# A change to a kernel

A Trainium2 kernel in raw Bass. Each change is traced through the code before it is run; then its result is given, and at the end why.

## The inputs

From the reference program:

~~~python
kernel_name = 'mk_adj_ffn_d1_adj_r2_8a59fe'
~~~

The reference program's inputs, by name, type and shape:

~~~text
x: float32 [8, 2048, 128]
adj: float32 [2048, 2048]
L0_gnn_W: float32 [128, 128]
L0_ffn_router_w: float32 [8, 128]
L0_ffn_w1: float32 [8, 128, 128]
L0_ffn_b1: float32 [8, 128]
L0_ffn_w2: float32 [8, 128, 128]
L0_ffn_b2: float32 [8, 128]
~~~

## The kernel

This version passes the check below. Parts that the changes do not touch are left out, as marked.

~~~python
import concourse.bass as bass
from concourse import mybir
from contextlib import ExitStack
FP32 = mybir.dt.float32
FP32R = mybir.dt.float32r
ALU = mybir.AluOpType
ACT = mybir.ActivationFunctionType
AX = mybir.AxisListType
P = 128
class Plan:
    pass
def wait(eng, semaphore, n):
    if not isinstance(n, int) or n > 0:
        eng.wait_ge(semaphore, n)
def block(m, k):
    return 16 * k + m if k < 8 else 16 * m + k - 120
def gnn_moe_kernel(nc, x, adj, gnn_w, router_w, w1, b1, w2, b2, out):
    B, N, D = x.shape
    E = router_w.shape[0]
    MB = N // P
    CW = 512
    Q = CW // P
    U = 2 * MB
    v = Plan()
    v.x, v.adj, v.gnn_w, v.router_w, v.w1, v.b1, v.w2, v.b2, v.out = x, adj, gnn_w, router_w, w1, b1, w2, b2, out
    v.B, v.N, v.D, v.E, v.MB, v.CW, v.Q, v.U = B, N, D, E, MB, CW, Q, U
    v.EPS = 1e-5
    assert D == P and MB == 16 and B == 2 * Q and E == 8
    v.s_dram = nc.dram_tensor("s_scratch", (MB, P, 2, MB, P), FP32, kind="Internal").ap()
# ... lines 30 to 35 stand in the diff
    with ctx:
        limit = nc.sbuf_usable_end
        cursor = [nc.sbuf_base]
        def sb(name, shape, dt, at=None):
            c = cursor if at is None else at
            size = 4
            for n in shape[1:]:
                size *= n
            c[0] = (c[0] + 63) // 64 * 64
            t = nc.alloc_sbuf_tensor_at(name, shape, dt, offset=c[0])
            c[0] += size
            return t
        def sem(name):
            return ctx.enter_context(nc.semaphore(name))
        v.banks = [ctx.enter_context(nc.psum_tensor(f"bank{i}", [P, 512], FP32)) for i in range(8)]
        v.ident = sb("ident", [P, P], FP32)
        v.one_col = sb("one_col", [P, 1], FP32)
        v.neg_half = sb("neg_half", [P, MB], FP32)
        v.rev_iota = sb("rev_iota", [P, MB, E], FP32)
        v.gnn_w_sb = sb("gnn_w_sb", [P, P], FP32)
# ... lines 56 to 79 left out
        for i, start in enumerate((y0_at, misc, stage_at[1])):
# ... lines 81 to 99 left out
        v.x_var = sb("x_var", [P, U, Q], FP32, at)
        v.x_rstd = sb("x_rstd", [P, U, Q], FP32, at)
# ... lines 102 to 109 left out
        v.z_t = sb("z_t", [P, CW], FP32, at)
        v.z_hl = sb("z_hl", [P, 2, CW], FP32R, at)
# ... lines 112 to 115 left out
        T = v.T = 4 * Q
        v.logits = sb("logits", [P, T, E], FP32, at)
        assert at[0] <= setup_at[0], at
        at = [at[0]]
        v.same = sb("same", [P, T, E], FP32, at)
        v.key = sb("key", [P, T, E], FP32, at)
        v.is_1st = sb("is_1st", [P, T, E], FP32, at)
        v.others = sb("others", [P, T, E], FP32, at)
        v.is_2nd = sb("is_2nd", [P, T, E], FP32, at)
        v.shifted = sb("shifted", [P, T, E], FP32, at)
        v.expo = sb("expo", [P, T, E], FP32, at)
        v.picked = sb("picked", [P, T, E], FP32, at)
        v.top = sb("top", [P, T], FP32, at)
        v.top_key = sb("top_key", [P, T], FP32, at)
# ... lines 130 to 132 left out
        v.inv_top = sb("inv_top", [P, T], FP32, at)
        v.gate_parts = sb("gate_parts", [P, T, 32], FP32, at)
        assert at[0] <= setup_at[0], (at, setup_at)
        at = [late]
        v.gate_x = sb("gate_x", [P, T, 32], FP32, at)
# ... lines 138 to 150 left out
        v.o_t = sb("o_t", [P, CW], FP32, at)
# ... lines 152 to 188 left out
def project_program(nc, sem, v):
    Q, CW, MB = v.Q, v.CW, v.MB
    ps_x, ps_p = v.banks[4], [v.banks[5] if k % 2 or k >= v.MB else v.banks[3] for k in range(v.U)]
# ... lines 192 to 210 left out
    def slot(k):
        return k % 4 if k < MB else k % 2
    def loads_until(k):
        return 16 * (k // 4 + 1) if k < MB else 16 * (MB // 4 + (k - MB) // 2 + 1)
    def load(sp, k):
        h, m = place(k)
        free = k - 3 if k < MB else k - 1
        wait(sp, xt_turned, free)
        wait(sp, x_mv_done, free)
        sp.dma_start(v.x_raw[slot(k)][:, :, :], v.x_units[h, m]).then_inc(x_in[slot(k)], 16)
    def average_w(pe):
        pe.matmul(ps_p[1][:, 0:P], v.mean_of[:, :], v.gnn_w_sb[:, :], start=True, stop=True).then_inc(w_mean_done, 1)
    def centre_w(dve):
        dve.wait_ge(w_mean_done, 1)
        dve.tensor_tensor(out=v.gnn_w_sb[:, :], in0=v.gnn_w_sb[:, :], in1=ps_p[1][:, 0:P],
                          op=ALU.subtract).then_inc(w_centred, 1)
    def statistics(dve, k):
        raw = v.x_raw[slot(k)]
        dve.wait_ge(x_in[slot(k)], loads_until(k))
# ... lines 230 to 236 left out
        dve.tensor_reduce(out=v.x_var[:, k, :], in_=v.x_mv[:, :, 1:3], axis=AX.X, op=ALU.add).then_inc(x_var_done, 1)
# ... lines 238 to 243 left out
    def scale_kept(pool, k):
# ... lines 245 to 248 left out
        pool.tensor_tensor(out=hw, in0=hw, in1=v.x_rstd[:, k, :, None].to_broadcast([P, Q, P]),
                           op=ALU.mult).then_inc(hw_scaled, 1)
    def wait_scaled(eng, k):
        eng.wait_ge(hw_scaled, min(k + 1, KEPT_RAW))
        if k >= KEPT_RAW:
            eng.wait_ge(hw_kept, k + 1)
    def scale_by_d(pool, k):
        _, m = place(k)
        pool.wait_ge(x_rstd_done, k + 1)
        pool.tensor_scalar(v.y_scale[:, m, :], v.x_rstd[:, k, :], v.d_inv[:, m:m + 1], None,
                           ALU.mult).then_inc(y_scale_done, 1)
    def turn_x(pe, k):
        pe.wait_ge(x_in[slot(k)], loads_until(k))
        wait(pe, xt_copied, k)
        for q in range(Q):
            last = pe.transpose(ps_x[:, q * P:(q + 1) * P], v.x_raw[slot(k)][:, q, :], v.ident[:, :])
        last.then_inc(xt_turned, 1)
    def copy_x(act, k):
        act.wait_ge(xt_turned, k + 1)
        wait(act, hw_done, k - 1)
        act.activation(v.x_t[k % 2][:, :], ps_x[:, :], ACT.Copy).then_inc(xt_copied, 1)
    def project(pe, k):
# ... lines 271 to 273 left out
        elif k < MB:
            wait(pe, hw_kept, k - 1)
# ... lines 276 to 283 left out
    def keep(act, k):
        _, m = place(k)
        act.wait_ge(hw_done, k + 1)
        if k < KEPT_RAW:
            act.activation(v.hw0[:, m, :], ps_p[k][:, :], ACT.Copy).then_inc(hw_kept, 1)
# ... lines 289 to 294 left out
    def scale(dve, k):
# ... lines 296 to 302 left out
        dve.tensor_tensor(out=v.y1_whole[m][:, :].rearrange("p (q f) -> p q f", f=P),
                          in0=ps_p[k][:, :].rearrange("p (q f) -> p q f", f=P),
                          in1=v.y_scale[:, m, :, None].to_broadcast([P, Q, P]), op=ALU.mult).then_inc(y1_made, 1)
    def high(act, k):
        _, m = place(k)
        act.wait_ge(y1_made, m + 1)
        act.activation(v.y1[m][:, 0, :], v.y1_whole[m][:, :], ACT.Copy).then_inc(y1_hi_done, 1)
    def low(dve, k):
        _, m = place(k)
        dve.wait_ge(y1_hi_done, m + 1)
        dve.tensor_tensor(out=v.y1[m][:, 1, :], in0=v.y1_whole[m][:, :],
                          in1=v.y1[m][:, 0, :].bitcast(FP32), op=ALU.subtract).then_inc(y1_lo_done, 1)
# ... lines 315 to 318 left out
def stage_program(nc, sem, v):
    MB, Q = v.MB, v.Q
# ... lines 321 to 340 left out
    def diagonal(dve, u):
# ... lines 342 to 344 left out
        dve.scalar_tensor_tensor(out=v.s_tri[:, b, :], in0=v.ident[:, :], scalar=v.deg_neg[:, n:n + 1],
                                 in1=v.s_tri[:, b, :], op0=ALU.mult, op1=ALU.add).then_inc(diag_done, 1)
    def high_direct(act, u):
# ... lines 348 to 351 left out
        wait(act, st.acc_done, u - 1)
        wait(act, st.stage_out[u % 2], 16 * (u // 2))
        act.activation(v.stage[u % 2][:, 0, n:MB, :], direct(u), ACT.Copy).then_inc(hi_made, 1)
    def low_direct(dve, u):
        n = column(u)
        dve.wait_ge(hi_made, st.ops_before[u] + 1)
        dve.tensor_tensor(out=v.stage[u % 2][:, 1, n:MB, :], in0=direct(u),
                          in1=v.stage[u % 2][:, 0, n:MB, :].bitcast(FP32), op=ALU.subtract).then_inc(lo_made, 1)
# ... lines 360 to 367 left out
    def high_group(act, u, g):
# ... lines 369 to 371 left out
        act.activation(v.stage[u % 2][:, 0, a:b, :].rearrange("p m f -> p (m f)"), ps_t[G % 2][:, 0:(b - a) * P],
                       ACT.Copy).then_inc(hi_made, 1)
    def low_group(dve, u, g):
# ... lines 375 to 377 left out
        dve.tensor_tensor(out=v.stage[u % 2][:, 1, a:b, :].rearrange("p m f -> p (m f)"),
                          in0=ps_t[G % 2][:, 0:(b - a) * P],
                          in1=v.stage[u % 2][:, 0, a:b, :].rearrange("p m f -> p (m f)").bitcast(FP32),
                          op=ALU.subtract).then_inc(lo_made, 1)
# ... lines 382 to 384 left out
def setup_stage(nc, sem, v):
    E, MB, CW, Q, N = v.E, v.MB, v.CW, v.Q, v.N
# ... lines 387 to 404 left out
    SET = [r % 3 if r < 8 else 3 + (r - 8) % 6 for r in range(MB)]
# ... lines 406 to 410 left out
    STEPS = 5
# ... lines 412 to 427 left out
    v.deg_steps_until = lambda n: STEPS * part_of(n) + 5
    v.deg_steps = STEPS * len(PARTS)
# ... lines 430 to 437 left out
    def sync(sp):
        for r, j in enumerate(ROWS):
# ... lines 440 to 448 left out
    def gpsimd(pool):
# ... lines 450 to 454 left out
        for e in range(E):
            pool.memset(v.rev_iota[:, :, e:e + 1], float(E - e)).then_inc(consts_made, 1)
# ... lines 457 to 459 left out
        def add_columns(j):
            pool.wait_ge(relued, until_row(j))
            wait(pool, col_added, 14 - j)
            for a, b in ((0, min(j, 8)), (8, j)):
                if b > a:
# ... lines 465 to 467 left out
                    else:
                        last = pool.tensor_tensor(out=into, in0=into, in1=row, op=ALU.add)
            last.then_inc(col_added, 1)
        def root(p):
            a, b = PARTS[p]
            pool.wait_ge(deg_step, STEPS * p + 4)
            pool.tensor_tensor(out=v.d_inv[:, a:b], in0=v.deg_safe[:, a:b], in1=v.neg_half[:, a:b],
                               op=ALU.pow).then_inc(d_ready, 1)
        for r, j in enumerate(ROWS):
# ... lines 477 to 490 left out
    def scalar(act):
# ... lines 492 to 508 left out
        for r, j in enumerate(ROWS):
# ... lines 510 to 535 left out
    def tensor(pe):
        pe.wait_ge(consts_made, 6 + E)
        def turn(r, j, g):
            n = first_group[r] + g
            s = SET[r]
            if g == 0:
                same = [i for i in range(r + 1) if SET[i] == s]
                pe.wait_ge(low_in[s], 16 * len(same))
                if j:
                    pe.wait_ge(up_in[s], 16 * len([i for i in same if ROWS[i]]))
# ... lines 546 to 570 left out
        for r, j in enumerate(ROWS):
# ... lines 572 to 590 left out
    def vector(dve):
# ... lines 592 to 594 left out
        def add(r, j, g):
# ... lines 596 to 599 left out
            dve.tensor_tensor(out=row_part(j, a, b),
                              in0=ps_a[n % 3][:, 0:(b - a) * P].rearrange("p (a f) -> p a f", f=P),
                              in1=low[s][:, a * P:b * P].rearrange("p (a f) -> p a f", f=P),
                              op=ALU.add).then_inc(summed, 1)
        def degrees(p):
            a, b = PARTS[p]
            first = STEPS * p
            dve.wait_ge(relued, until_row(a))
            dve.tensor_reduce(out=v.deg_row[:, a:b], in_=v.deg_low[:, a:b, :], axis=AX.X, op=ALU.add).then_inc(deg_step, 1)
            dve.wait_ge(deg_step, first + 1)
            dve.wait_ge(col_done, MB - a)
            dve.tensor_tensor(out=v.deg_raw[:, a:b], in0=ps_d[p][:, a:b], in1=v.deg_row[:, a:b], op=ALU.add).then_inc(deg_step, 1)
            dve.wait_ge(deg_step, first + 2)
            dve.tensor_scalar(v.deg_none[:, a:b], v.deg_raw[:, a:b], 0.0, None, ALU.is_le).then_inc(deg_step, 1)
            dve.wait_ge(deg_step, first + 3)
            dve.scalar_tensor_tensor(out=v.deg_safe[:, a:b], in0=v.deg_raw[:, a:b], scalar=0.5, in1=v.deg_none[:, a:b],
                                     op0=ALU.mult, op1=ALU.add).then_inc(deg_step, 1)
            dve.wait_ge(deg_step, first + 4)
            dve.tensor_scalar(v.deg_neg[:, a:b], v.deg_safe[:, a:b], -2.0, None, ALU.mult).then_inc(deg_step, 1)
        def outward():
            dve.wait_ge(d_ready, len(PARTS))
            dve.tensor_scalar(v.d_out[:, :], v.d_inv[:, :], -0.5, None, ALU.mult).then_inc(d_out_made, 1)
        def y_low(m):
            dve.wait_ge(y_hi_done, MB - m)
            dve.scalar_tensor_tensor(out=v.y0_lo[:, m, :], in0=v.hw0[:, m, :], scalar=v.d_inv[:, m:m + 1],
                                     in1=v.y0_hi[:, m, :].bitcast(FP32), op0=ALU.mult,
                                     op1=ALU.subtract).then_inc(y_lo_done, 1)
        pr.centre_w(dve)
        for r, j in enumerate(ROWS):
            for k in jobs(r):
                pr.statistics(dve, k)
            for g in range(n_groups(j)):
                add(r, j, g)
# ... lines 633 to 660 left out
def graph_stage(nc, sem, v):
    B, E, MB, CW, Q, U, T = v.B, v.E, v.MB, v.CW, v.Q, v.U, v.T
# ... lines 663 to 669 left out
    x1_done = sem("x1_done")
    mv_done = sem("mv_done")
    var_done = sem("var_done")
    rstd_done = sem("rstd_done")
    z_done = sem("z_done")
    res_done = sem("res_done")
    zt_done = sem("zt_done")
    z_t_done = sem("z_t_done")
    z_hi_done = sem("z_hi_done")
    z_lo_done = sem("z_lo_done")
    logits_done = sem("logits_done")
    logits_copied = sem("logits_copied")
    route_step = sem("route_step")
    shift_done = sem("shift_done")
    exp_done = sem("exp_done")
    gate_done = sem("gate_done")
    gate_turned = sem("gate_turned")
    pad_made = sem("pad_made")
    res_out = [sem(f"res_out{h}") for h in range(2)]
    z_out = [sem(f"z_out{h}") for h in range(2)]
# ... lines 690 to 698 stand in the diff
        return u // MB
    def node_block(u):
        return MB - 1 - u if u < MB else u - MB
    def unit(u):
# ... lines 703 to 715 stand in the diff
        elif u > 0:
            eng.wait_ge(sems[0], 16 * u)
    def sync(sp):
        def store_stage(u):
            sp.wait_ge(st.lo_made, st.ops_before[u + 1])
            sp.dma_start(v.s_dram[node_block(u)], v.stage[u % 2][:, :, :, :].bitcast(FP32)).then_inc(st.stage_out[u % 2], 16)
        def load_stage(n):
            s = (n + 1) % 2
            sp.wait_ge(acc_done, MB + n - 1)
            if n == 2:
                for i in range(2):
                    sp.wait_ge(st.stage_out[i], 16 * 7)
            sp.dma_start(v.stage[s][:, :, :, :].bitcast(FP32), v.s_dram[n]).then_inc(stage_in[s], 16)
        def load_x(u):
            wait(sp, x1_done, u)
            sp.dma_start(v.x_res[:, :, :], v.x_units[half(u), node_block(u)]).then_inc(x_res_in, 16)
        def store_unit(u):
            sp.wait_ge(res_done, u + 1)
            sp.dma_start(v.res_dram[unit(u)], v.res[:, :, :].rearrange("p q f -> p (q f)")).then_inc(res_out[half(u)], 16)
            sp.wait_ge(z_hi_done, u + 1)
            sp.wait_ge(z_lo_done, u + 1)
            sp.dma_start(v.z_dram[unit(u)], v.z_hl[:, :, :].bitcast(FP32)).then_inc(z_out[half(u)], 16)
        v.store_unit, v.store_gates = store_unit, store_gates
        sp.wait_ge(v.summed, v.all_groups)
        for u in range(U):
            if MB < u + 1 < U and node_block(u + 1) >= 2:
# ... lines 742 to 752 left out
            if u >= 7 and u % 4 == 3:
                store_gates(sp, (u - 7) // 4)
            if u == U - 2:
# ... lines 756 to 758 left out
    def tensor(pe):
        def turn_z(u):
            pe.wait_ge(z_done, u + 1)
            wait(pe, z_t_done, u)
# ... lines 763 to 765 left out
        def route(u):
            pe.wait_ge(z_t_done, u + 1)
            wait(pe, logits_copied, u)
            for q in range(Q):
                last = pe.matmul(ps_r[:, q * E:(q + 1) * E], v.z_t[:, q * P:(q + 1) * P], v.rwt_sb[:, :],
                                 start=True, stop=True)
            last.then_inc(logits_done, 1)
        def between(u, i):
# ... lines 774 to 787 left out
            if i == 12:
                if u:
                    turn_z(u - 1)
                for g in groups[2:4] if u else ():
                    st.turn_group(pe, u + 1, g)
            if u and i == 15:
                route(u - 1)
        pe.wait_ge(v.relued, v.all_groups)
        for u in range(U):
            h = half(u)
            if h == 0:
                s = u % 2
                pe.wait_ge(st.lo_made, st.ops_before[u + 1])
                order = range(MB - 1, -1, -1)
            else:
                s = (u + 1) % 2
                if node_block(u) >= 2:
                    pe.wait_ge(stage_in[s], 16 * (node_block(u) // 2))
                order = range(MB)
            wait(pe, evicted, u - 1)
            out = acc[u % 2]
            for i, m in enumerate(order):
                if u == 0:
                    pe.wait_ge(v.y_lo_done, MB - m)
                if u == MB:
                    pe.wait_ge(pr.y1_lo_done, m + 1)
                y_hi, y_lo = (v.y0_hi[:, m, :], v.y0_lo[:, m, :]) if h == 0 else (v.y1[m][:, 0, :], v.y1[m][:, 1, :])
                s_hi, s_lo = v.stage[s][:, 0, m, :], v.stage[s][:, 1, m, :]
                pe.matmul(out[:, :], s_hi, y_hi, start=(i == 0), stop=False)
                pe.matmul(out[:, :], s_hi, y_lo, start=False, stop=False)
                last = pe.matmul(out[:, :], s_lo, y_hi, start=False, stop=(i == MB - 1))
# ... lines 819 to 825 stand in the diff
            wait(act, res_done, u)
            n = node_block(u)
            act.activation(v.x1[:, :, :].rearrange("p q f -> p (q f)"), acc[u % 2][:, :], ACT.Relu,
                           scale=v.d_out[:, n:n + 1]).then_inc(evicted, 1)
        def copy_z(u):
            act.wait_ge(zt_done, u + 1)
            wait(act, logits_done, u)
            wait(act, z_lo_done, u)
# ... lines 834 to 840 stand in the diff
        def store_last(u):
            act.wait_ge(res_done, u + 1)
            act.dma_start(v.res_dram[unit(u)], v.res[:, :, :].rearrange("p q f -> p (q f)")).then_inc(res_out[1], 16)
            act.wait_ge(z_hi_done, u + 1)
            act.wait_ge(z_lo_done, u + 1)
            act.dma_start(v.z_dram[unit(u)], v.z_hl[:, :, :].bitcast(FP32)).then_inc(z_out[1], 16)
        act.wait_ge(v.d_out_made, 1)
        for u in range(U):
            ahead = u + 1 < MB
            ks = jobs(u)
            if u:
                evict(u - 1)
            if ahead and u:
                st.high_direct(act, u + 1)
            for g in range(4):
                if ks and g < 2:
                    pr.copy_x(act, ks[g])
                if ks and g >= 2:
                    pr.high(act, ks[g - 2])
                if u and ahead and g < st.n_groups(u + 1):
                    st.high_group(act, u + 1, g)
            if u:
                copy_z(u - 1)
            if u >= 5 and u % 4 == 1:
                exps((u - 5) // 4)
# ... lines 866 to 872 stand in the diff
            pool.tensor_tensor(out=v.rstd[:, :], in0=v.var_eps[:, :], in1=v.neg_half[:, 0:Q],
                               op=ALU.pow).then_inc(rstd_done, 1)
            pool.wait_ge(rstd_done, u + 1)
            wait(pool, zt_done, u)
            for q in range(Q):
                last = pool.tensor_scalar(v.z[:, q, :], v.x1[:, q, :], v.mv[:, q, 0:1], v.rstd[:, q:q + 1],
                                          ALU.subtract, ALU.mult)
            last.then_inc(z_done, 1)
            pool.wait_ge(z_done, u + 1)
            landed(pool, res_out, u)
            pool.tensor_tensor(out=v.res[:, :, :], in0=v.x1[:, :, :], in1=v.z[:, :, :], op=ALU.add).then_inc(res_done, 1)
        pool.wait_ge(v.summed, v.all_groups)
        pool.memset(v.gate_parts[:, :, 3 * E:], 0.0).then_inc(pad_made, 1)
        for u in range(U):
            if u:
                finish_unit(u - 1)
            if jobs(u + 1):
                pr.invert(pool, jobs(u + 1))
                for k in jobs(u + 1):
                    pr.scale_by_d(pool, k)
            if u == MB + 4:
                pool.wait_ge(acc_done, MB)
                v.zero_rows(pool)
            if u == MB + 5:
                v.weights_low(pool)
        finish_unit(U - 1)
    def vector(dve):
        def mid(u):
            dve.wait_ge(evicted, u + 1)
            dve.wait_ge(x_res_in, 16 * (u + 1))
            dve.tensor_tensor(out=v.x1[:, :, :], in0=v.x1[:, :, :], in1=v.x_res[:, :, :], op=ALU.add).then_inc(x1_done, 1)
            dve.wait_ge(x1_done, u + 1)
            for q in range(Q):
                dve.bn_stats(out=v.stats[:, q, :], in_=v.x1[:, q, :])
            dve.drain()
            wait(dve, z_done, u)
            for q in range(Q):
                last = dve.bn_aggr(out=v.mv[:, q, :], in_=v.stats[:, q, :])
            last.then_inc(mv_done, 1)
            dve.wait_ge(mv_done, u + 1)
# ... lines 913 to 953 stand in the diff
            dve.wait_ge(exp_done, batch + 1)
            dve.tensor_reduce(out=v.sum_all[:, :], in_=v.expo[:, :, :], axis=AX.X, op=ALU.add)
            dve.wait_ge(route_step, first + 1)
            dve.tensor_tensor(out=v.picked[:, :, :], in0=v.expo[:, :, :], in1=v.same[:, :, :],
# ... lines 958 to 984 stand in the diff
            if u:
                mid(u - 1)
            if ahead and u:
                st.low_direct(dve, u + 1)
            for g in range(4):
                if u and ahead and g < st.n_groups(u + 1):
                    st.low_group(dve, u + 1, g)
                if ks and g < 2:
                    pr.scale(dve, ks[g])
                if ks and g >= 2:
                    pr.low(dve, ks[g - 2])
# ... lines 996 to 1002 stand in the diff
                st.diagonal(dve, u + 2)
            if u:
# ... lines 1005 to 1023 stand in the diff
    zero_made = sem("zero_made")
    w_hi_made = sem("w_hi_made")
    w_lo_made = sem("w_lo_made")
    z_in = [sem(f"z_in{i}") for i in range(2)]
    c_in = [sem(f"c_in{i}") for i in range(2)]
    c_all_in = [sem(f"c_all_in{i}") for i in range(4)]
    r_in = [sem(f"r_in{i}") for i in range(2)]
    h_done = sem("h_done")
    gelu_done = sem("gelu_done")
    gated_done = sem("gated_done")
    hi_done = sem("hi_done")
    lo_done = sem("lo_done")
    o_done = sem("o_done")
    ot_copied = sem("ot_copied")
    o_turned = sem("o_turned")
    fin_done = sem("fin_done")
    stored = [sem(f"stored{i}") for i in range(2)]
    def load_weights(sp):
        sp.dma_start(v.w_raw[:, 0, :, :], v.w1.rearrange("e d h -> d e h")).then_inc(weights_in[0], 16)
# ... lines 1043 to 1045 left out
    def weights_high(act):
        for i, high in enumerate((v.w1_hi, v.w2_hi)):
            act.wait_ge(weights_in[i], 16)
            act.activation(high[:, :, :], v.w_raw[:, i, :, :], ACT.Copy).then_inc(w_hi_made, 1)
        act.wait_ge(b2_in, 32)
        act.wait_ge(zero_made, 3)
        act.activation(v.b2_parts[0:2 * E, :], v.b2_raw[:, :], ACT.Copy).then_inc(w_hi_made, 1)
    def zero_rows(pool):
        for rows in (v.b2_parts, v.c_parts[0], v.c_parts[1]):
            pool.memset(rows[:, :].bitcast(FP32), 0.0).then_inc(zero_made, 1)
    def weights_low(pool):
        for i, (high, low) in enumerate(((v.w1_hi, v.w1_lo), (v.w2_hi, v.w2_lo))):
            pool.wait_ge(w_hi_made, i + 1)
            pool.tensor_tensor(out=low[:, :, :], in0=v.w_raw[:, i, :, :], in1=high[:, :, :].bitcast(FP32),
                               op=ALU.subtract).then_inc(w_lo_made, 1)
        pool.wait_ge(w_hi_made, 3)
        pool.tensor_tensor(out=v.b2_lo[:, :], in0=v.b2_raw[0:E, :], in1=v.b2_parts[0:E, :].bitcast(FP32),
                           op=ALU.subtract).then_inc(w_lo_made, 1)
    def place_b2_low(sp):
        sp.wait_ge(w_lo_made, 3)
        sp.dma_start(v.b2_parts[2 * E:3 * E, :].bitcast(FP32), v.b2_lo[:, :].bitcast(FP32)).then_inc(b2_placed, 16)
# ... lines 1067 to 1075 stand in the diff
        known = isinstance(u, int)
        if not known:
            u = sp.snap(u)
        if known and u == 1:
            sp.wait_ge(v.acc_done, U - 1)
        unit_gates = v.c_dram[bass.ds(u, 1)]
        for half in range(2):
            first = half * E // 2
            wait(sp, gated_done, E * (u - 2) + first + E // 2 if not known else 0)
            sp.dma_start(v.c_all[s][:, first:first + E // 2, :],
                         unit_gates[:, first:first + E // 2, :].rearrange(
                             "a e n -> (a e) n").partition_broadcast(P)).then_inc(c_all_in[2 * s + half], 16)
            if half == 0:
                wait(sp, h_done, E * u - E)
                sp.dma_start(v.z_e[s][:, :, :].bitcast(FP32),
                             v.z_dram[bass.ds(u, 1)].rearrange("a p h n -> (a p) h n")).then_inc(z_in[s], 16)
        wait(sp, o_done, E * u - 2 * E + 1)
        for rows, part in (((0, 2 * E), (E, 3 * E)), ((2 * E, 3 * E), (E, 2 * E))):
            sp.dma_start(v.c_parts[s][rows[0]:rows[1], :].bitcast(FP32),
                         unit_gates[:, part[0]:part[1], :].rearrange("a e n -> (a e) n")).then_inc(c_in[s], 16)
        wait(sp, fin_done, u - 1)
        sp.dma_start(v.r_e[s][:, :],
                     v.res_dram[bass.ds(u, 1)].rearrange("a p n -> (a p) n")).then_inc(r_in[s], 16)
    def load_first(sp):
        for stored, count in v.half_stores[0]:
            sp.wait_ge(stored, count)
        sp.wait_ge(zero_made, 3)
        load_unit(sp, 0, 0, 0)
    v.load_first = load_first
    def sync(sp):
        load_unit(sp, 0, 1, 1)
        with sp.Fori(1, MB // 2) as h:
            for s in range(2):
                load_unit(sp, h, s, 2 * h + s)
        for stored, count in v.half_stores[1]:
            sp.wait_ge(stored, count)
        with sp.Fori(MB // 2, MB) as h:
            for s in range(2):
                load_unit(sp, h, s, 2 * h + s)
    def gpsimd(pool):
        def store(h, s, u):
            pool.wait_ge(fin_done, u + 1)
            half, n = (0, u) if isinstance(u, int) else (u // MB, u & (MB - 1))
# ... lines 1119 to 1125 stand in the diff
    def tensor(pe):
        def up_product(s, u, e):
            t = E * u + e
            k = e % 2
            if e == 0:
                pe.wait_ge(z_in[s], 8 * u + (16 - 8 * s))
            wait(pe, gelu_done, t - 1)
            pe.matmul(ps_h[k][:, :], v.w1_hi[:, e, :], v.z_e[s][:, 0, :], start=True, stop=False)
            pe.matmul(ps_h[k][:, :], v.w1_hi[:, e, :], v.z_e[s][:, 1, :], start=False, stop=False)
            pe.matmul(ps_h[k][:, :], v.w1_lo[:, e, :], v.z_e[s][:, 0, :], start=False, stop=True).then_inc(h_done, 1)
        def down_product(s, u, e):
            t = E * u + e
            if e == 0:
                wait(pe, ot_copied, u - 1)
                pe.wait_ge(c_in[s], 16 * u + (32 - 16 * s))
                pe.matmul(ps_o[s][:, :], v.b2_parts[:, :], v.c_parts[s][:, :], start=True, stop=False)
            pe.wait_ge(hi_done, t + 1)
            hi, lo = v.g_hi[e % R], v.g_lo[e % R]
            pe.matmul(ps_o[s][:, :], v.w2_lo[:, e, :], hi[:, :], start=False, stop=False)
            pe.matmul(ps_o[s][:, :], v.w2_hi[:, e, :], hi[:, :], start=False, stop=False)
            pe.wait_ge(lo_done, t + 1)
            pe.matmul(ps_o[s][:, :], v.w2_hi[:, e, :], lo[:, :], start=False, stop=(e == E - 1)).then_inc(o_done, 1)
        def turn_out(u):
            pe.wait_ge(ot_copied, u + 1)
            wait(pe, fin_done, u)
            for q in range(Q):
                last = pe.transpose(ps_t[:, q * P:(q + 1) * P], v.o_t[:, q * P:(q + 1) * P], v.ident[:, :])
# ... lines 1153 to 1156 left out
        def body(h, s, u):
            known = isinstance(u, int)
            for e in range(E):
                up_product(s, u, e)
                if e >= LAG:
                    down_product(s, u, e - LAG)
                elif not (known and u == 0):
                    down_product(1 - s, u - 1, E + e - LAG)
                if e == 4 and not (known and u == 0):
                    turn_out(u - 1)
                if known:
                    graph_tail(v.tail_tensor, E * u + e)
        over_units(pe, body)
        for e in range(E - LAG, E):
            down_product(1, U - 1, e)
        turn_out(U - 1)
    def scalar(act):
        def gelu(u, e):
            t = E * u + e
            act.wait_ge(h_done, t + 1)
            wait(act, gated_done, t - R + 1)
            act.activation(v.act_h[e % R][:, :], ps_h[e % 2][:, :], ACT.Gelu,
                           bias=v.b1_sb[:, e:e + 1]).then_inc(gelu_done, 1)
        def high(u, e):
            t = E * u + e
            act.wait_ge(gated_done, t + 1)
            wait(act, o_done, t - R + 1)
            act.activation(v.g_hi[e % R][:, :], v.gated[e % R][:, :], ACT.Copy).then_inc(hi_done, 1)
# ... lines 1185 to 1191 stand in the diff
                gelu(u, e)
                if e >= 1:
                    high(u, e - 1)
                elif not (known and u == 0):
                    high(u - 1, E - 1)
                if e == 3 and not (known and u == 0):
                    copy_out(u - 1, 1 - s)
                if known:
                    graph_tail(v.tail_scalar, E * u + e)
        over_units(act, body)
        high(U - 1, E - 1)
        copy_out(U - 1, 1)
    def vector(dve):
        def scale(u, s, e):
            t = E * u + e
            if e % (E // 2) == 0:
                dve.wait_ge(c_all_in[2 * s + e // (E // 2)], 8 * u + (16 - 8 * s))
            dve.wait_ge(gelu_done, t + 1)
            wait(dve, hi_done, t - R + 1)
            dve.tensor_tensor(out=v.gated[e % R][:, :], in0=v.c_all[s][:, e, :], in1=v.act_h[e % R][:, :],
                              op=ALU.mult).then_inc(gated_done, 1)
        def low(u, e):
            dve.wait_ge(hi_done, E * u + e + 1)
            dve.tensor_tensor(out=v.g_lo[e % R][:, :], in0=v.gated[e % R][:, :],
                              in1=v.g_hi[e % R][:, :].bitcast(FP32), op=ALU.subtract).then_inc(lo_done, 1)
        def finish(u, s):
            dve.wait_ge(o_turned, u + 1)
            dve.wait_ge(r_in[s], 8 * u + (16 - 8 * s))
            wait(dve, stored[s], 8 * u - 8 * s)
            dve.tensor_tensor(out=v.fin[s][:, :], in0=ps_t[:, :], in1=v.r_e[s][:, :], op=ALU.add).then_inc(fin_done, 1)
        def body(h, s, u):
            known = isinstance(u, int)
            for e in range(E):
                scale(u, s, e)
                if e >= 1:
                    low(u, e - 1)
                elif not (known and u == 0):
                    low(u - 1, E - 1)
                if e == 6 and not (known and u == 0):
                    finish(u - 1, 1 - s)
                if known:
                    graph_tail(v.tail_vector, E * u + e)
        over_units(dve, body)
        low(U - 1, E - 1)
        finish(U - 1, 1)
# ... lines 1237 to 1240 left out
def kernel(**inputs):
# ... lines 1242 to 1246 left out
    for name in _INS:
        a = np.ascontiguousarray(inputs[name])
        arrays[f"in_{name}"] = a
        args.append(nc.dram_tensor(f"in_{name}", a.shape, mybir.dt.from_np(a.dtype), kind="ExternalInput").ap())
    args.append(nc.dram_tensor("out", inputs["x"].shape, FP32, kind="ExternalOutput").ap())
# ... lines 1252 to 1254 left out
~~~

## The check

Each version is built for the chip and then run in the instruction-level simulator with its race detector on. The run must end, and the outputs must be finite and agree with the reference within bounds. A version can fail by a data race, a semaphore race, a deadlock, NaN or inf, wrong values, a read of memory that it has not written, or a refusal by the build. The simulator fills memory that was never written with NaN and refuses most reads of bytes that still belong to an earlier tile.

## Change 1, to the kernel above

~~~diff
--- before.py
+++ after.py
@@ -30,6 +30,8 @@
     v.z_dram = nc.dram_tensor("z_scratch", (U, P, 2, CW), FP32, kind="Internal").ap()
     v.c_dram = nc.dram_tensor("c_scratch", (U, 3 * E, CW), FP32, kind="Internal").ap()
     v.res_dram = nc.dram_tensor("res_scratch", (U, P, CW), FP32, kind="Internal").ap()
+    v.by_tile = lambda t: t.rearrange("p (q g t) -> p q g t", g=4, t=32)
+    v.by_group = lambda t: t.rearrange("p (g q t) -> p q g t", g=4, t=32)
     v.x_units = x.rearrange("(h q) (n p) f -> h n p q f", q=Q, p=P)
     v.out_units = out.rearrange("(h q) (n p) f -> h n p q f", q=Q, p=P)
     ctx = ExitStack()
@@ -690,9 +692,9 @@
     gate_out = [sem(f"gate_out{h}") for h in range(2)]
     gate_last = sem("gate_last")
     v.acc_done = acc_done
-    v.half_stores = [[(res_out[h], 16 * MB), (z_out[h], 16 * MB), (gate_out[h], 64 * MB - 256 * h)]
+    v.half_stores = [[(res_out[h], 16 * MB), (z_out[h], 16 * MB), (gate_out[h], 16 * MB - 64 * h)]
                      for h in range(2)]
-    v.half_stores[1].append((gate_last, 256))
+    v.half_stores[1].append((gate_last, 64))
     STEPS_A, STEPS_B = 11, 6
     STEPS = STEPS_A + STEPS_B
     def half(u):
@@ -703,13 +705,15 @@
         return MB * half(u) + node_block(u)
     def jobs(u):
         return [MB + 2 * (u - 8), MB + 2 * (u - 8) + 1] if 8 <= u < MB else []
+    def slot(u):
+        return 3 - u % 4 if u < MB else u % 4
     def store_gates(eng, batch):
         eng.wait_ge(gate_turned, batch + 1)
-        for u in range(4 * batch, 4 * batch + 4):
-            rows = v.c_dram[unit(u)].rearrange("e (q g t) -> g e q t", q=Q, g=4)
-            for g in range(4):
-                eng.dma_start(rows[g], v.gate_x[32 * g:32 * g + 3 * E, Q * (u % 4):Q * (u % 4) + Q, :]).then_inc(
-                    gate_last if batch == U // 4 - 1 else gate_out[half(u)], 16)
+        w = min(unit(4 * batch), unit(4 * batch + 3))
+        rows = v.c_dram[w:w + 4].rearrange("w e (g c) -> g e w c", g=4)
+        for g in range(4):
+            eng.dma_start(rows[g], v.gate_x[32 * g:32 * g + 3 * E, :, :].rearrange(
+                "e (w q) t -> e w (q t)", q=Q)).then_inc(gate_last if batch == U // 4 - 1 else gate_out[half(4 * batch)], 16)
     def landed(eng, sems, u):
         if u > MB:
             eng.wait_ge(sems[1], 16 * (u - MB))
@@ -819,7 +823,7 @@
                 if i == MB - 1:
                     last.then_inc(acc_done, 1)
                 between(u, i + 1)
-        v.tail_tensor = {5: [(turn_z, U - 1)], 7: [(route, U - 1)]}
+        v.tail_tensor = {7: [(turn_z, U - 1)], 10: [(route, U - 1)]}
     def scalar(act):
         def evict(u):
             act.wait_ge(acc_done, u + 1)
@@ -834,7 +838,7 @@
             act.activation(v.z_t[:, :], ps_z[:, :], ACT.Copy).then_inc(z_t_done, 1)
             landed(act, z_out, u)
             act.wait_ge(z_t_done, u + 1)
-            act.activation(v.z_hl[:, 0, :], v.z_t[:, :], ACT.Copy).then_inc(z_hi_done, 1)
+            act.activation(v.by_group(v.z_hl[:, 0, :]), v.by_tile(v.z_t[:, :]), ACT.Copy).then_inc(z_hi_done, 1)
         def exps(batch):
             act.wait_ge(shift_done, batch + 1)
             act.activation(v.expo[:, :, :], v.shifted[:, :, :], ACT.Exp).then_inc(exp_done, 1)
@@ -866,7 +870,7 @@
             if u == MB + 5:
                 v.weights_high(act)
         evict(U - 1)
-        v.tail_scalar = {6: [(copy_z, U - 1)], 8: [(store_last, U - 1)], 9: [(exps, 7)]}
+        v.tail_scalar = {8: [(copy_z, U - 1)], 12: [(store_last, U - 1)], 17: [(exps, 7)]}
     def gpsimd(pool):
         def finish_unit(u):
             pool.wait_ge(var_done, u + 1)
@@ -913,41 +917,43 @@
             dve.tensor_scalar(v.var_eps[:, :], v.mv[:, :, 1], v.EPS, None, ALU.add).then_inc(var_done, 1)
         def z_low(u):
             dve.wait_ge(z_hi_done, u + 1)
-            dve.tensor_tensor(out=v.z_hl[:, 1, :], in0=v.z_t[:, :], in1=v.z_hl[:, 0, :].bitcast(FP32),
-                              op=ALU.subtract).then_inc(z_lo_done, 1)
+            dve.tensor_tensor(out=v.by_group(v.z_hl[:, 1, :]), in0=v.by_tile(v.z_t[:, :]),
+                              in1=v.by_group(v.z_hl[:, 0, :].bitcast(FP32)), op=ALU.subtract).then_inc(z_lo_done, 1)
         def copy_logits(u):
             dve.wait_ge(logits_done, u + 1)
-            dve.tensor_copy(v.logits[:, Q * (u % 4):Q * (u % 4) + Q, :].rearrange("p q e -> p (q e)"),
+            dve.tensor_copy(v.logits[:, Q * slot(u):Q * slot(u) + Q, :].rearrange("p q e -> p (q e)"),
                             ps_r[:, 0:Q * E]).then_inc(logits_copied, 1)
         def spread(t):
             return t[:, :, None].to_broadcast([P, T, E])
-        def pick(batch):
-            first = STEPS * batch
-            dve.wait_ge(logits_copied, 4 * batch + 4)
-            for n, (values, chosen) in enumerate(((v.logits, v.is_1st), (v.others, v.is_2nd))):
-                k = first + 6 * n
-                dve.tensor_reduce(out=v.top[:, :], in_=values[:, :, :], axis=AX.X, op=ALU.max).then_inc(route_step, 1)
-                dve.wait_ge(route_step, k + 1)
-                if n == 0:
-                    wait(dve, exp_done, batch)
-                    dve.tensor_tensor(out=v.shifted[:, :, :], in0=values[:, :, :], in1=spread(v.top),
-                                      op=ALU.subtract).then_inc(shift_done, 1)
-                dve.tensor_tensor(out=v.same[:, :, :], in0=values[:, :, :], in1=spread(v.top),
-                                  op=ALU.is_equal).then_inc(route_step, 1)
-                dve.wait_ge(route_step, k + 2)
-                dve.tensor_tensor(out=v.key[:, :, :], in0=v.same[:, :, :], in1=v.rev_iota[:, :, :],
-                                  op=ALU.mult).then_inc(route_step, 1)
-                dve.wait_ge(route_step, k + 3)
-                dve.tensor_reduce(out=v.top_key[:, :], in_=v.key[:, :, :], axis=AX.X, op=ALU.max).then_inc(route_step, 1)
-                dve.wait_ge(route_step, k + 4)
-                dve.tensor_tensor(out=chosen[:, :, :], in0=v.key[:, :, :], in1=spread(v.top_key),
-                                  op=ALU.is_equal).then_inc(route_step, 1)
-                dve.wait_ge(route_step, k + 5)
-                if n == 0:
-                    dve.scalar_tensor_tensor(out=v.others[:, :, :], in0=chosen[:, :, :], scalar=-3.0e38, in1=values[:, :, :],
-                                             op0=ALU.mult, op1=ALU.add).then_inc(route_step, 1)
-                    dve.wait_ge(route_step, k + 6)
-        def weigh(batch):
+        choices = ((v.logits, v.is_1st), (v.others, v.is_2nd))
+        def largest(batch, n):
+            values, k = choices[n][0], STEPS * batch + 6 * n
+            if n == 0:
+                dve.wait_ge(logits_copied, 4 * batch + 4)
+            dve.tensor_reduce(out=v.top[:, :], in_=values[:, :, :], axis=AX.X, op=ALU.max).then_inc(route_step, 1)
+            dve.wait_ge(route_step, k + 1)
+            if n == 0:
+                wait(dve, exp_done, batch)
+                dve.tensor_tensor(out=v.shifted[:, :, :], in0=values[:, :, :], in1=spread(v.top),
+                                  op=ALU.subtract).then_inc(shift_done, 1)
+            dve.tensor_tensor(out=v.same[:, :, :], in0=values[:, :, :], in1=spread(v.top),
+                              op=ALU.is_equal).then_inc(route_step, 1)
+        def first_of(batch, n):
+            (values, chosen), k = choices[n], STEPS * batch + 6 * n
+            dve.wait_ge(route_step, k + 2)
+            dve.tensor_tensor(out=v.key[:, :, :], in0=v.same[:, :, :], in1=v.rev_iota[:, :, :],
+                              op=ALU.mult).then_inc(route_step, 1)
+            dve.wait_ge(route_step, k + 3)
+            dve.tensor_reduce(out=v.top_key[:, :], in_=v.key[:, :, :], axis=AX.X, op=ALU.max).then_inc(route_step, 1)
+            dve.wait_ge(route_step, k + 4)
+            dve.tensor_tensor(out=chosen[:, :, :], in0=v.key[:, :, :], in1=spread(v.top_key),
+                              op=ALU.is_equal).then_inc(route_step, 1)
+            dve.wait_ge(route_step, k + 5)
+            if n == 0:
+                dve.scalar_tensor_tensor(out=v.others[:, :, :], in0=chosen[:, :, :], scalar=-3.0e38, in1=values[:, :, :],
+                                         op0=ALU.mult, op1=ALU.add).then_inc(route_step, 1)
+                dve.wait_ge(route_step, k + 6)
+        def add_picked(batch):
             first = STEPS * batch + STEPS_A
             dve.tensor_tensor(out=v.same[:, :, :], in0=v.is_1st[:, :, :], in1=v.is_2nd[:, :, :],
                               op=ALU.add).then_inc(route_step, 1)
@@ -958,27 +964,41 @@
                               op=ALU.mult).then_inc(route_step, 1)
             dve.wait_ge(route_step, first + 2)
             dve.tensor_reduce(out=v.sum_top[:, :], in_=v.picked[:, :, :], axis=AX.X, op=ALU.add).then_inc(route_step, 1)
+        def weigh(batch):
+            first = STEPS * batch + STEPS_A
             dve.wait_ge(route_step, first + 3)
             dve.scalar_tensor_tensor(out=v.guarded[:, :], in0=v.sum_all[:, :], scalar=1e-12, in1=v.sum_top[:, :],
                                      op0=ALU.mult, op1=ALU.max).then_inc(route_step, 1)
             dve.wait_ge(route_step, first + 4)
             dve.reciprocal(v.inv_top[:, :], v.guarded[:, :]).then_inc(route_step, 1)
             dve.wait_ge(route_step, first + 5)
+            wait(dve, gate_turned, batch)
+            dve.tensor_tensor(out=v.gate_parts[:, :, 0:E], in0=v.picked[:, :, :], in1=spread(v.inv_top),
+                              op=ALU.mult).then_inc(route_step, 1)
+        def split_gate(batch):
             gate, high, low = (v.gate_parts[:, :, i * E:(i + 1) * E] for i in range(3))
-            wait(dve, gate_turned, batch)
-            dve.tensor_tensor(out=gate, in0=v.picked[:, :, :], in1=spread(v.inv_top), op=ALU.mult).then_inc(route_step, 1)
-            dve.wait_ge(route_step, first + 6)
+            dve.wait_ge(route_step, STEPS * batch + STEPS)
             dve.tensor_copy(high.bitcast(FP32R), gate)
             dve.drain()
             dve.tensor_tensor(out=low.bitcast(FP32R), in0=gate, in1=high, op=ALU.subtract).then_inc(gate_done, 1)
+        def turn_gates(batch):
             dve.wait_ge(gate_done, batch + 1)
             dve.wait_ge(pad_made, 1)
             if batch > 4:
-                dve.wait_ge(gate_out[1], 256 * (batch - 4))
+                dve.wait_ge(gate_out[1], 64 * (batch - 4))
             else:
-                wait(dve, gate_out[0], 256 * batch)
+                wait(dve, gate_out[0], 64 * batch)
             dve.transpose(v.gate_x[:, :, :].rearrange("p t c -> p (t c)"),
                           v.gate_parts[:, :, :].rearrange("p t c -> p (t c)")).then_inc(gate_turned, 1)
+        def pick(batch):
+            for n in range(2):
+                largest(batch, n)
+                first_of(batch, n)
+        def share(batch):
+            add_picked(batch)
+            weigh(batch)
+            split_gate(batch)
+            turn_gates(batch)
         for u in range(U):
             ahead = u + 1 < MB
             ks = jobs(u)
@@ -996,7 +1016,7 @@
                 if g == 1 and u >= 5 and u % 4 == 1:
                     pick((u - 5) // 4)
                 if g == 1 and u >= 6 and u % 4 == 2:
-                    weigh((u - 6) // 4)
+                    share((u - 6) // 4)
             for k in jobs(u + 1):
                 pr.statistics(dve, k)
             if u + 2 < MB:
@@ -1005,19 +1025,22 @@
                 z_low(u - 1)
                 copy_logits(u - 1)
         mid(U - 1)
-        v.tail_vector = {6: [(z_low, U - 1)], 8: [(copy_logits, U - 1), (pick, 7)], 10: [(weigh, 7)]}
+        v.tail_vector = {9: [(z_low, U - 1)], 11: [(copy_logits, U - 1)], 15: [(largest, 7, 0)], 19: [(first_of, 7, 0)],
+                         23: [(largest, 7, 1)], 27: [(first_of, 7, 1)], 31: [(add_picked, 7)], 35: [(weigh, 7)],
+                         39: [(split_gate, 7)], 43: [(turn_gates, 7)]}
     stage = Plan()
     stage.sync, stage.gpsimd, stage.tensor, stage.scalar, stage.vector = sync, gpsimd, tensor, scalar, vector
     return stage
 def graph_tail(parts, t):
-    for part, u in parts.get(t, []):
-        part(u)
+    for part, *of in parts.get(t, []):
+        part(*of)
 def expert_stage(nc, sem, v):
     E, MB, CW, Q, U, R = v.E, v.MB, v.CW, v.Q, v.U, v.R
     ps_h = [v.banks[2], v.banks[3]]
     ps_o = [v.banks[0], v.banks[1]]
     ps_t = v.banks[5]
     LAG = 3
+    KNOWN = 6
     weights_in = [sem(f"weights_in{i}") for i in range(2)]
     b2_in = sem("b2_in")
     b2_placed = sem("b2_placed")
@@ -1067,9 +1090,9 @@
     v.load_weights, v.weights_high, v.weights_low, v.place_b2_low = load_weights, weights_high, weights_low, place_b2_low
     v.zero_rows = zero_rows
     def over_units(eng, body):
-        for s in range(2):
-            body(0, s, s)
-        with eng.Fori(1, U // 2) as h:
+        for u in range(KNOWN):
+            body(u // 2, u % 2, u)
+        with eng.Fori(KNOWN // 2, U // 2) as h:
             for s in range(2):
                 body(h, s, 2 * h + s)
     def load_unit(sp, h, s, u):
@@ -1119,7 +1142,8 @@
             rows = v.out_units[bass.ds(half, 1), bass.ds(n, 1)]
             pool.dma_start(rows.rearrange("a c p q f -> p (a c q) f"),
                            v.fin[s][:, :].rearrange("p (q f) -> p q f", f=P)).then_inc(stored[s], 16)
-        v.store_gates(pool, U // 4 - 1)
+            if isinstance(u, int) and u == KNOWN - 1:
+                v.store_gates(pool, U // 4 - 1)
         over_units(pool, store)
         for s in range(2):
             pool.wait_ge(stored[s], 16 * (U // 2))
@@ -1185,7 +1209,7 @@
         def copy_out(u, s):
             act.wait_ge(o_done, E * u + E)
             wait(act, o_turned, u)
-            act.activation(v.o_t[:, :], ps_o[s][:, :], ACT.Copy).then_inc(ot_copied, 1)
+            act.activation(v.by_tile(v.o_t[:, :]), v.by_group(ps_o[s][:, :]), ACT.Copy).then_inc(ot_copied, 1)
         def body(h, s, u):
             known = isinstance(u, int)
             for e in range(E):
~~~

### Trace

1. The hunks in order:
   - Views `by_tile` (columns q,g,t) and `by_group` (columns g,q,t) are added.
   - `gate_out` and `gate_last` totals shrink fourfold.
   - `slot(u)` is new, and `store_gates` now issues four DMAs per batch.
   - Tail positions move: PE 7 and 10, ACT 8, 12 and 17.
   - `copy_z` and `z_low` write `z_hl` permuted.
   - `copy_logits` uses `slot`.
   - `pick` and `weigh` are split into six functions, and `gate_out` waits become 64 per batch.
   - The vector tail is spread over t=9..43, and `graph_tail` unpacks arguments.
   - `KNOWN = 6` units are unrolled.
   - The last gate store moves to after `store` of unit 5.
   - `copy_out` permutes `ps_o` back into `o_t`.

2. Gate store addresses. For batch 0, `unit(0..3)` is 15,14,13,12, so `w` = 12, and `slot` gives 3,2,1,0, which equals unit minus w. Batch 3 (u=12..15) has units 3..0, w=0, slots 3..0. Batch 4 (u=16..19) has units 16..19, w=16, slots 0..3. Batch 7 has w=28. The slice `c_dram[w:w+4]` is [4,24,512] and becomes g,[24,4,128]. The source `gate_x[32g:32g+24]` of [24,16,32] becomes [24,4,128], with T index 4w+q. Shapes and units match.

3. Do the columns of c and z agree? `gate_parts[p,T,c]` has p=32g+t. The 32x32 block transpose gives `gate_x[32g+c,T,t]`. The store puts (q,t) at column 128g+32q+t. `z_hl` through `by_group` puts token (q,g,t) at 128g+32q+t as well, and `z_low` reads the high half through the same view. `route` reads `z_t`, which stays in tile order, so logits remain per tile q.

4. The way back. `ps_o` columns follow `z_e` and `c_parts`, both grouped. `copy_out` reads `by_group(ps_o)` at (q,g,t) and writes `by_tile(o_t)`, so `o_t[:, q*P:(q+1)*P]` is again tile q, as `turn_out` and the tile-ordered `res_dram` require. `b2_parts` multiplies `c_parts` in the same grouped order. The elementwise `scale` uses `c_all` beside `act_h`, also grouped.

5. Operand rules. The views have three free dimensions, stride (32,128,1), with partitions in dim 0. The Trainium skill's page on DVE scalar operands names the two-tensor form as three 3-D patterns, and its SBUF page carries partitions in a separate channel count, so three free steps fit. `copy_out` is a ScalarE read of PSUM to SBUF in 4-byte elements. That is legal, since the narrow-write rule is not involved.

6. Semaphore totals. Four DMAs of 16 make 64 per batch. Half 0 has batches 0..3, giving 256 = 16*16. Half 1 has batches 4..6 on `gate_out[1]`, giving 192 = 256-64. Batch 7 puts 64 on `gate_last`. `turn_gates(1)` waits for 64 on half 0, batch 4 for 256, batch 5 for 64 on half 1, batch 7 for 192. Batch 7's DMAs use another semaphore, so no other increments fill that count. Batch 6 is stored by `sync` at u=31, after `share(6)` at u=30.

7. Logits reuse. At u=5, `pick(0)` runs at g==1, before `copy_logits(4)` at the loop's end. That copy now writes slot 3 instead of 0. `first_of(0,0)` waited for `route_step` k+6, after the last read of logits, and the copy follows on the same engine. The changed slot exposes nothing.

8. Route steps with STEPS=17. For n=0, `largest` makes 1,2 and `first_of` makes 3,4,5,6. For n=1 the counts are 7,8 then 9,10,11. `add_picked` makes 12,13,14, `weigh` 15,16,17. The split functions retain waits k+1..k+6, first+3..first+5, and `split_gate` waits 17*batch+17, equal to the former first+6. `gate_turned` is still awaited before `gate_parts` is written. `pad_made` and `gate_done` remain before the transpose. No wait was lost in the split.

9. Can the tail cycle? PE t=7 turns z with `z_done` 32 from pool's `finish_unit(31)`, before its store loop. ACT t=8 needs `zt_done` 32 and gelu 8. PE reaches `up_product` 8 right after its t=7 tail. DVE t=9 needs `z_hi_done` 32 from ACT t=8. PE t=10 needs `z_t_done` 32, and its earlier `down_product(0,0,7)` needs `lo_done` 8 from DVE t=8. DVE t=11 needs the PE t=10 route, and ACT t=12 needs DVE t=9. DVE t=15 increments `shift_done` to 8, ACT t=17 raises `exp_done` to 8, DVE t=31 consumes it. Each edge points to an earlier position.

10. Is the moved last gate store blocked? Pool waits `fin_done` 6 from DVE body 6 (e==6), beyond the tail at t=43, so `gate_turned` 8 is already coming. `sync` loads units 2..15 before waiting for `gate_last` 64, so DVE reaches body 6 without that store. No wait runs the other way. Units 16..31 load after that wait, so their c rows are ordered.

11. Unrolled units. `over_units` now runs u=0..5 as integers and `Fori(3,16)` covers 6..31. For u=2: `z_in[0]` waits 16+16=32, its second load; u=3 waits 24+8=32 on `z_in[1]`; u=5 waits 48. `c_in[0]` at u=2 waits 64, four DMAs. `stored[0]` at finish(2) waits 16. The largest tail key, 43, lies below 48, so every part is emitted. Pool's integer path takes `(0, u)`, right for u<16.

12. Do the delayed tail buffers meet expert buffers? New overlap in time exists with `o_t` (first written t=11), `fin[0]` (t=14) and `fin[1]` (t=22). Whether `gate_x` and `o_t` are disjoint rests on left-out lines between them. Routing scratch sits below `setup_at[0]` by assertion. The placement of `fin` is in left-out lines and cannot be decided here.

13. PSUM. `ps_h` uses banks 2,3, `ps_o` 0,1, and `ps_t` bank 5, first written at PE t=12. Those of `ps_z` and `ps_r` are left out. ACT reads `ps_z` after PE t=7 and DVE reads `ps_r` after PE t=10, both semaphore-ordered. No printed line places an expert bank under them.

14. Weighing: the column permutation, counts and tail order all agree. The riskiest new access is the delayed routing scratch beside late expert buffers, whose full placement is unseen. The riskiest printed one is the permuted c/z pairing, closed by `v.by_tile(v.o_t[:, :]), v.by_group(ps_o[s][:, :])`. The forecast is a pass, with residual risk of an alias in the left-out layout.

Verdict before the run: it passes the check (chance of passing: 82 in 100).

### Result

The version passed the check. It also gave the right result on a Trainium2 chip.

## Why change 1 passed

A near version failed with a semaphore race:

~~~text
SemaphoreRace: DVE (I-7247) waits for semaphore $182 gate_out0 >= 64, which can be met by SP (I-339) (incremented it to 16), SP (I-340) (incremented it to 32), SP (I-341) (incremented it to 48), SP (I-342) (incremented it to 64) and also by SP (I-351) (incremented it to 208), SP (I-352) (incremented it to 224), SP (I-353) (incremented it to 240), SP (I-354) (incremented it to 256): on hardware the wait may pass after either.
~~~

From that version to this one (the hunks that bear on the fault; 4 others are left out):

~~~diff
--- before.py
+++ after.py
@@ -691,7 +693,7 @@
     gate_last = sem("gate_last")
     v.acc_done = acc_done
-    v.half_stores = [[(res_out[h], 16 * MB), (z_out[h], 16 * MB), (gate_out[h], 64 * MB - 256 * h)]
+    v.half_stores = [[(res_out[h], 16 * MB), (z_out[h], 16 * MB), (gate_out[h], 16 * MB - 64 * h)]
                      for h in range(2)]
-    v.half_stores[1].append((gate_last, 256))
+    v.half_stores[1].append((gate_last, 64))
     STEPS_A, STEPS_B = 11, 6
     STEPS = STEPS_A + STEPS_B
@@ -704,11 +706,13 @@
     def jobs(u):
         return [MB + 2 * (u - 8), MB + 2 * (u - 8) + 1] if 8 <= u < MB else []
+    def slot(u):
+        return 3 - u % 4 if u < MB else u % 4
     def store_gates(eng, batch):
         eng.wait_ge(gate_turned, batch + 1)
-        for u in range(4 * batch, 4 * batch + 4):
-            rows = v.c_dram[unit(u)].rearrange("e (q g t) -> g e q t", q=Q, g=4)
-            for g in range(4):
-                eng.dma_start(rows[g], v.gate_x[32 * g:32 * g + 3 * E, Q * (u % 4):Q * (u % 4) + Q, :]).then_inc(
-                    gate_last if batch == U // 4 - 1 else gate_out[half(u)], 16)
+        w = min(unit(4 * batch), unit(4 * batch + 3))
+        rows = v.c_dram[w:w + 4].rearrange("w e (g c) -> g e w c", g=4)
+        for g in range(4):
+            eng.dma_start(rows[g], v.gate_x[32 * g:32 * g + 3 * E, :, :].rearrange(
+                "e (w q) t -> e w (q t)", q=Q)).then_inc(gate_last if batch == U // 4 - 1 else gate_out[half(4 * batch)], 16)
     def landed(eng, sems, u):
         if u > MB:
~~~

The passing version holds because the count and the number of stores agree. `store_gates` issues four DMAs per batch, each adding 16, so batch 0 ends at exactly 64. That is what `wait(dve, gate_out[0], 64 * batch)` asks before `turn_gates(1)` overwrites `gate_x`. Batch 1's stores wait for `gate_turned` 2, which that same transpose raises, so they cannot help fill the count. In half 1, batches 4 to 6 reach 192, and `gate_last` takes 64.

The near version already had the 64-based waits, which are absent from the diff between the two. It kept the loop of four units by four groups: 16 DMAs, 256 per batch. The message shows this: SP I-339 to I-342 bring `gate_out0` to 64, while I-351 to I-354 carry it from 192 to 256. The wait could pass with twelve reads of `gate_x` still outstanding. The original kernel was protected by `256 * batch`.

The deciding rule is the Trainium skill's on DMA: DMAs in flight that share a semaphore can fill a count in any order, so only the full sum shows that all have finished. The message reports the same ambiguity. The new column order also holds: `z_hl` and the gate rows are both grouped, and `copy_out` restores tile order before `turn_out`.

The trace in hindsight. The forecast was right. Step 6 decided it: four DMAs of 16 make 64 per batch, against waits of 64, 256, 64 and 192 for batches 1, 4, 5 and 7; all recount correctly. Step 5 is false where it says "The views have three free dimensions, stride (32,128,1)": that is `by_group` only, while `by_tile` has (128,32,1). Step 12 rested on left-out lines for `fin`, and also for `gate_x` and `o_t`, since lines between them are not printed. Step 13 left the banks of `ps_z` and `ps_r` open. The simulator pass settles these doubts about aliases and banks for the checker; the chip run adds a right result there.

To carry over. When a change merges or splits the DMAs that read a buffer, recount the increments per batch and compare them with every wait that guards the buffer's reuse, and with the final totals. A wait below the full sum does not show which DMAs have finished, unless each increment it leaves out is ordered after the wait or after the increments it counts.
